# A change to a kernel

A Trainium2 kernel in Tile. Each change is traced through the code before it is run; then its result is given, and at the end why.

## The inputs

The reference program's inputs, by name, type and shape:

~~~text
x: float32 [64, 64, 256]
ctx_1024: float32 [64, 256, 256]
mask_BxS2_bf0: bool [64, 256]
L0_xattn_Wq: float32 [256, 256]
L0_xattn_bq: float32 [256]
L0_xattn_Wk: float32 [256, 256]
L0_xattn_bk: float32 [256]
L0_xattn_Wv: float32 [256, 256]
L0_xattn_bv: float32 [256]
L0_xattn_Wo: float32 [256, 256]
L0_xattn_bo: float32 [256]
L0_attn_Wq: float32 [256, 128]
L0_attn_Wk: float32 [256, 128]
L0_attn_Wg1: float32 [256, 16]
L0_attn_Wg2: float32 [16, 128]
L0_attn_Wv: float32 [256, 256]
L0_attn_Wg: float32 [256, 256]
L0_attn_bg: float32 [256]
L0_attn_Wo: float32 [256, 256]
L0_ffn_shared_gate: float32 [256, 704]
L0_ffn_shared_up: float32 [256, 704]
L0_ffn_shared_down: float32 [704, 256]
L0_ffn_routed_gate: float32 [7, 256, 704]
L0_ffn_routed_up: float32 [7, 256, 704]
L0_ffn_routed_down: float32 [7, 704, 256]
L0_ffn_Wr: float32 [256, 7]
L0_ffn_routing_bias: float32 [7]
~~~

## The kernel

This version passes the check below. Parts that the changes do not touch are left out, as marked.

~~~python
from contextlib import ExitStack
import numpy as np
import concourse.bass as bass
import concourse.tile as tile
from concourse import mybir
from concourse._compat import with_exitstack
F32 = mybir.dt.float32
U8 = mybir.dt.uint8
U32 = mybir.dt.uint32
I32 = mybir.dt.int32
F32R = mybir.dt.float32r
BF16 = mybir.dt.bfloat16
AF = mybir.ActivationFunctionType
ALU = mybir.AluOpType
PSUM = bass.MemoryType.PSUM
DRAM = bass.MemoryType.DRAM
P = 128
D = 256
NB = 64
SQ = 64
SK = 256
H = 16
TB = 512
NBLK = NB * SQ // TB
NT = TB // P
BPB = TB // SQ
HID = 704
TT = 384
NTT = TT // P
NTILE = (2 * NB * SQ + 7 * (TT - 1)) // TT
SHARED_FIRST = 4
WK = 2 * HID
WCOLS = 2 * WK + 6 * D
# ... lines 34 to 36 left out
_CONST = [
    ("ident", P), ("rope", 3 * SK), ("causal", SK), ("iota", 8), ("mean", P), ("head", H),
    ("red", P + 8), ("ltri", P), ("tile_no", 64), ("slot_no", P + 1),
]
_AT, _W = {}, 0
# ... lines 42 to 44 left out
def _constants():
    p = np.arange(P)
    c = {}
    c["ident"] = np.eye(P)
    inv = (np.float32(1.0) / np.float32(10000.0) ** (np.arange(0, 16, 2, dtype=np.float32) / np.float32(16))).astype(np.float32)
    t = (np.arange(SK, dtype=np.float32)[None, :] * inv[:, None]).astype(np.float32)
    cos, sin = np.cos(t)[(p // 8) % 8], np.sin(t)[(p // 8) % 8]
    c["rope"] = np.concatenate([-sin, cos, sin], 1)
    i = (p % SQ)[:, None]
    j = np.arange(SK)[None, :]
    c["causal"] = np.where(j - i >= SK - SQ + 1, NEG, 0.0)
    c["iota"] = np.broadcast_to(np.arange(8)[None, :], (P, 8))
    c["mean"] = ((p // 8)[:, None] == (p // 8)[None, :]) / 16.0
    c["head"] = ((p // 8)[:, None] == np.arange(H)[None, :]) / 16.0
    c["red"] = np.arange(P + 8)[None, :] == (p // 8 * 8 + 7)[:, None]
# ... lines 60 to 65 left out
def perceiver_layer(ctx: ExitStack, tc: tile.TileContext, a: dict, out: bass.AP):
    nc = tc.nc
    x = a["x"]
    keep = ctx.enter_context(tc.tile_pool(name="keep", bufs=1))
    def const(pool, name):
        lo, hi = _AT[name]
        t = pool.tile([P, hi - lo], F32, tag=f"c_{name}", name=f"c_{name}")
        nc.sync.dma_start(t, a["const"][:, lo:hi])
        return t
    def rows(pool, name, k=2):
        src = a[name]
        t = pool.tile([P, k, src.shape[1]], F32, tag=f"w_{name}", name=f"w_{name}")
        nc.sync.dma_start(t, src.rearrange("(k p) n -> p k n", p=P))
# ... lines 79 to 83 left out
    def spread(pool, name):
        n = a[name].shape[0]
        t = pool.tile([P, n], F32, tag=f"s_{name}", name=f"s_{name}")
        nc.sync.dma_start(t, a[name].unsqueeze(0).to_broadcast([P, n]))
        return t
    ident = const(keep, "ident")
    eps = keep.tile([P, 1], F32, tag="eps", name="eps")
    nc.vector.memset(eps, EPS)
    dr = ctx.enter_context(tc.tile_pool(name="dram", bufs=1, space=DRAM))
    xn_d = dr.tile([NB * SQ, D], F32, tag="xn_d", name="xn_d")
    xs_d = dr.tile([NB * SQ, D], F32, tag="xs_d", name="xs_d")
    tiles = lambda t, lo, n: t[lo * P : (lo + n) * P, :].rearrange("(t p) d -> p t d", p=P)
    NG = NB * SQ // P
    logit = keep.tile([P, NG, 8], F32, tag="logit", name="logit")
    def split(hi, lo, src, eng):
        nc.scalar.copy(hi, src)
        eng.tensor_sub(lo, src, hi.bitcast(F32))
    half = keep.tile([P, NT], F32, tag="half", name="half")
    nc.vector.memset(half, -0.5)
    def layernorm(xb, xn, sb):
        st = sb.tile([P, NT, 6], F32, tag="ln_st", name="ln_st", bufs=2)
        mv = sb.tile([P, NT, 2], F32, tag="ln_mv", name="ln_mv", bufs=2)
        rs = sb.tile([P, NT], F32, tag="ln_rs", name="ln_rs", bufs=2)
        for t in range(NT):
            nc.vector.bn_stats(st[:, t, :], xb[:, t, :])
            nc.vector.bn_aggr(mv[:, t, :], st[:, t, :])
        nc.vector.tensor_scalar_add(rs, mv[:, :, 1], EPS)
        nc.gpsimd.tensor_tensor(rs, rs, half, ALU.pow)
        for t in range(NT):
            nc.vector.tensor_scalar(
                xn[:, t, :], xb[:, t, :], mv[:, t, 0:1], rs[:, t : t + 1], ALU.subtract, ALU.mult
            )
    with ExitStack() as mix:
        cw = mix.enter_context(tc.tile_pool(name="mixw", bufs=1))
        sb = mix.enter_context(tc.tile_pool(name="mix", bufs=1))
        ps = mix.enter_context(tc.tile_pool(name="mixps", bufs=2, space=PSUM))
        dm = mix.enter_context(tc.tile_pool(name="mixdram", bufs=2, space=DRAM))
        def parts(shape, tag, pool=sb, bufs=None):
            kw = {} if bufs is None else {"bufs": bufs}
            return tuple(
                pool.tile(shape, F32R, tag=f"{tag}_{s}", name=f"{tag}_{s}", **kw) for s in "hl"
            )
        def weight(name, k=2):
            n = a[name].shape[1]
# ... lines 128 to 134 stand in the diff
            return w
        def project(pt, w, cols, xT):
            i = 0
            for k in range(2):
                for u, v in ((0, 0), (1, 0), (0, 1)):
                    nc.tensor.matmul(pt, w[u][:, k, cols], xT[v][:, k, :], start=(i == 0), stop=(i == 5))
                    i += 1
        def project_rows(pt, xT, cols, w, nk=2):
            i = 0
            for k in range(nk):
                for u, v in ((0, 0), (0, 1), (1, 0)):
                    nc.tensor.matmul(
                        pt, xT[u][:, k, cols], w[v][:, k, :], start=(i == 0), stop=(i == 3 * nk - 1)
# ... lines 148 to 180 stand in the diff
            nc.gpsimd.memset(t.bitcast(F32), 0.0)
        ctxs, cTs, vs, kds, qds = {}, {}, {}, {}, {}
        def load_ctx(bp):
            t = sb.tile([P, 2, 2 * SK], F32, tag="ctx", name="ctx")
            nc.sync.dma_start(t, a["ctxT"][bp])
            ctxs[bp] = t
        load_ctx(0)
# ... lines 188 to 210 stand in the diff
            if scale == 1.0:
                nc.gpsimd.tensor_sub(hl[1], T, hl[0].bitcast(F32))
            else:
# ... lines 214 to 219 stand in the diff
                        dst[i][par].rearrange("e r t -> r e t"), hl[i][par * 64 : par * 64 + 64].bitcast(F32)
                    )
# ... lines 222 to 230 stand in the diff
            cTs[bp] = cT
            for k in range(2):
# ... lines 233 to 260 stand in the diff
                    kd[part].rearrange("par e (f n) t -> (par e f) n t", n=8)[
# ... lines 262 to 268 stand in the diff
                        qs[32 * i + 16 * par : 32 * i + 16 * par + 16, :, par, :].bitcast(F32),
                        qds[blk][part][par].rearrange("e (f n) t -> (e f) n t", n=8)[
                            :, :, r * SQ : (r + 1) * SQ
                        ],
                    )
            pad = sb.tile([P, SK], U8, tag="pad", name="pad", bufs=3)
# ... lines 275 to 288 stand in the diff
            for i in range(2):
                n = 2 * g + i
                nc.tensor.matmul(
                    pt[:, i, :], qs[:, n].rearrange("p h q -> p (h q)"), ks[:, n, :],
                    start=True, stop=True,
                )
            for i in range(2):
                nc.vector.tensor_tensor_reduce(
                    out=pr[:, i, :], in0=pt[:, i, :], in1=neg, scale=-1.0, scalar=-NEG,
                    op0=ALU.add, op1=ALU.min, accum_out=mx[:, i : i + 1],
                )
            for i in range(2):
# ... lines 301 to 316 stand in the diff
                    nc.tensor.transpose(
                        pt[:, c2, i * P : (i + 1) * P], pr[:, i, c2 * P : (c2 + 1) * P], ident
# ... lines 319 to 324 stand in the diff
                        av[:, g % 2, :], v[:, c2, g * P : (g + 1) * P], pT[u][:, c2, :],
# ... lines 326 to 391 stand in the diff
            nc.scalar.activation(lt, pt, AF.Abs)
            nc.vector.tensor_scalar_min(g, pt, 0.0)
            nc.scalar.activation(lt, lt, AF.Exp, scale=-1.0)
            nc.scalar.activation(lt, lt, AF.Ln, bias=1.0)
# ... lines 396 to 450 stand in the diff
                        vt[:, t, :], sq[:, c, t * P : (t + 1) * P], hmean, start=(c == 0), stop=(c == 1)
                    )
            y, z, w = (one(t, 1, (P, NT, H)) for t in ("n_y", "n_z", "n_w"))
            nc.vector.tensor_scalar_add(z, vt, EPS)
            nc.scalar.activation(y, z, AF.Ln)
            nc.scalar.activation(y, y, AF.Exp, scale=-0.5)
            nc.vector.tensor_mul(w, y, y)
# ... lines 458 to 489 stand in the diff
                        pt[:, t, 0:7], xT[:, k, t * P : (t + 1) * P], wr[:, k, :],
                        start=(k == 0), stop=(k == 1),
                    )
            nc.vector.tensor_tensor(
# ... lines 494 to 504 stand in the diff
        mean, hmean, red = const(cw, "mean"), const(cw, "head"), const(cw, "red")
# ... lines 506 to 564 stand in the diff
        ps = moe.enter_context(tc.tile_pool(name="moeps", bufs=2, space=PSUM))
        dr = moe.enter_context(tc.tile_pool(name="moedram", bufs=1, space=DRAM))
        y_d = dr.tile([NTILE * TT, D], F32, tag="y_d", name="y_d")
        iota = const(wp, "iota")
        ltri = const(wp, "ltri")
        tile_no = const(wp, "tile_no")
        slot_no = const(wp, "slot_no")
        oh = [wp.tile([P, 7, NG], F32, tag=f"oh{c}", name=f"oh{c}") for c in range(2)]
        score = wp.tile([P, NG, 2], F32, tag="score", name="score")
        def route():
            nc.scalar.activation(logit[:, :, 0:7], logit[:, :, 0:7], AF.Sigmoid)
            nc.vector.memset(logit[:, :, 7:8], -1.0)
            at = sb.tile([P, NG, 2], F32, tag="at", name="at", bufs=1)
            top = sb.tile([P, NG, 8], F32, tag="top", name="top", bufs=1)
            idx = sb.tile([P, NG, 8], U32, tag="idx", name="idx", bufs=1)
            den = sb.tile([P, NG], F32, tag="den", name="den", bufs=1)
            for t in range(NG):
                nc.vector.max(top[:, t, :], logit[:, t, :])
                nc.vector.max_index(idx[:, t, :], top[:, t, :], logit[:, t, :])
            nc.vector.tensor_copy(at, idx[:, :, 0:2])
            nc.vector.tensor_add(den, top[:, :, 0], top[:, :, 1])
            nc.vector.reciprocal(den, den)
            nc.vector.tensor_tensor(
                score, top[:, :, 0:2], den.unsqueeze(2).to_broadcast([P, NG, 2]), ALU.mult
            )
            for c in range(2):
                nc.vector.tensor_tensor(
                    oh[c],
                    iota[:, 0:7].unsqueeze(2).to_broadcast([P, 7, NG]),
                    at[:, :, c].unsqueeze(1).to_broadcast([P, 7, NG]),
# ... lines 595 to 599 left out
        def dispatch():
            route()
            yield
            NE = 7 * NG
            one = lambda tag, shape, dt=F32: sb.tile(shape, dt, tag=tag, name=tag, bufs=1)
            any_ = one("d_any", [P, 7, NG])
            nc.vector.tensor_add(any_, oh[0], oh[1])
            anyb = one("d_anyb", [P, 7, NG], BF16)
            nc.vector.tensor_copy(anyb, any_)
            ltb = one("d_ltb", [P, P], BF16)
            nc.vector.tensor_copy(ltb, ltri)
            oneb = one("d_oneb", [P, P], BF16)
            nc.vector.memset(oneb, 1.0)
            flat = anyb.rearrange("p e g -> p (e g)")
            before = ps.tile([P, 7, NG], F32, tag="m", name="d_before")
            nc.tensor.matmul(before.rearrange("p e g -> p (e g)"), ltb, flat, start=True, stop=True)
            tot_ps = ps.tile([P, 7, NG], F32, tag="m", name="d_tot")
            nc.tensor.matmul(tot_ps.rearrange("p e g -> p (e g)"), oneb, flat, start=True, stop=True)
            tot = one("d_tots", [P, 7, NG])
            nc.scalar.copy(tot, tot_ps)
            yield
            keep1 = one("d_keep", [P, 7, NG])
            nc.vector.memset(keep1, 1.0)
            nc.vector.memset(keep1[:, :, 0:1], 0.0)
            incl = one("d_incl", [P, 7, NG])
            f2 = lambda t: t.rearrange("p e g -> p (e g)")
            nc.vector.tensor_tensor_scan(f2(incl), f2(keep1), f2(tot), 0.0, ALU.mult, ALU.add)
            pos = one("d_pos", [P, 7, NG])
            nc.vector.tensor_sub(pos, incl, tot)
            nc.vector.tensor_add(pos, pos, before)
            KT = NB * SQ // TT + 1
            cmp = one("d_cmp", [P, 7, KT])
            nc.vector.tensor_tensor(
                cmp, incl[:, :, NG - 1 : NG].to_broadcast([P, 7, KT]),
                tile_no[:, 0:KT].unsqueeze(1).to_broadcast([P, 7, KT]), ALU.is_gt,
            )
            nt = one("d_nt", [P, 7])
            nc.vector.tensor_reduce(nt, cmp, mybir.AxisListType.X, ALU.add)
            end = one("d_end", [P, 7])
            nc.vector.memset(keep1[:, 0, 0:7], 1.0)
            nc.vector.tensor_tensor_scan(end, keep1[:, 0, 0:7], nt, 0.0, ALU.mult, ALU.add)
            base = one("d_base", [P, 7])
            nc.vector.tensor_sub(base, end, nt)
            nc.vector.tensor_scalar_mul(base, base, float(TT))
            nc.vector.tensor_tensor(pos, pos, base.unsqueeze(2).to_broadcast([P, 7, NG]), ALU.add)
            yield
            ends = one("d_ends", [1, NTILE, 7])
            nc.vector.tensor_tensor(
                ends, end[0:1, :].unsqueeze(1).to_broadcast([1, NTILE, 7]),
                slot_no[0:1, 0:NTILE].unsqueeze(2).to_broadcast([1, NTILE, 7]), ALU.is_le,
            )
            expf = one("d_expf", [1, NTILE])
# ... lines 652 to 654 left out
            posf = one("d_posf", [P, 2, NG])
            for c in range(2):
                t = one("d_sel", [P, 7, NG])
# ... lines 658 to 662 left out
            lo_u, hi_u = one("d_lou", [P, 2, NG], U32), one("d_hiu", [P, 2, NG], U32)
            nc.vector.tensor_single_scalar(lo_u, posU, P - 1, ALU.bitwise_and)
            nc.vector.tensor_single_scalar(hi_u, posU, 7, ALU.logical_shift_right)
            lo, hi = one("d_lo", [P, 2, NG]), one("d_hi", [P, 2, NG])
            nc.vector.tensor_copy(lo, lo_u)
            nc.vector.tensor_copy(hi, hi_u)
            yield
            NS = NTILE * TT // P
            tok = ps.tile([P, 2, NS], F32, tag="m", name="d_tok")
            for c in range(2):
                for g in range(NG):
                    at_lo = sb.tile([P, P], BF16, tag="d_atlo", name="d_atlo", bufs=4)
                    at_hi = sb.tile([P, 2, NS], BF16, tag="d_athi", name="d_athi", bufs=4)
                    nc.vector.tensor_scalar(
                        at_lo, slot_no[:, 0:P], lo[:, c, g : g + 1], None, ALU.is_equal
                    )
                    nc.vector.tensor_scalar(
                        at_hi[:, 0, :], slot_no[:, 0:NS], hi[:, c, g : g + 1], slot_no[:, P : P + 1],
                        ALU.is_equal, ALU.mult,
                    )
                    nc.vector.tensor_scalar(
                        at_hi[:, 1, :], slot_no[:, 0:NS], hi[:, c, g : g + 1], float(g),
                        ALU.is_equal, ALU.mult,
# ... lines 686 to 690 left out
                    if g % 4 == 3:
                        yield
            tokf = one("d_tokf", [P, NS])
# ... lines 694 to 696 left out
            yield
        def weights(src):
            hi = sb.tile([P, WCOLS], F32R, tag="w_hi", name="w_hi")
            lo = sb.tile([P, WCOLS], F32R, tag="w_lo", name="w_lo")
            st = []
            for i in range(3):
                n = WCUT[i + 1] - WCUT[i]
                t = sb.tile([P, n], F32, tag=f"w_st{i}", name=f"w_st{i}", bufs=1)
                nc.sync.dma_start(t, src[:, WCUT[i] : WCUT[i + 1]])
                st.append(t)
            def split():
                for i in range(3):
                    n = WCUT[i + 1] - WCUT[i]
                    for j in range(2):
                        s = slice(j * (n // 2), (j + 1) * (n // 2))
                        d = slice(WCUT[i] + s.start, WCUT[i] + s.stop)
                        nc.scalar.copy(hi[:, d], st[i][:, s])
                        nc.vector.tensor_sub(lo[:, d], st[i][:, s], hi[:, d].bitcast(F32))
                        yield
            return hi, lo, split()
        def rows_T(r, nt):
# ... lines 718 to 720 left out
            for k in range(2):
                pt = ps.tile([P, TT], F32, tag="m", name="x_ps")
                for t in range(nt):
                    nc.tensor.transpose(pt[:, t * P : (t + 1) * P], r[t][:, k * P : (k + 1) * P], ident)
                nc.scalar.copy(xh[:, k, 0:n], pt[:, 0:n])
                nc.vector.tensor_sub(xl[:, k, 0:n], pt[:, 0:n], xh[:, k, 0:n].bitcast(F32))
            return xh, xl
        def hidden(w, x, n):
            (wh, wl), (xh, xl) = w, x
            hh = sb.tile([P, 6, TT], F32R, tag="hh", name="hh")
            hl = sb.tile([P, 5, TT], F32R, tag="hl", name="hl")
            def project(pt, at):
                i = 0
                for k in range(2):
                    o = slice(k * WK + at, k * WK + at + P)
                    for a_, b_ in ((wh, xh), (wl, xh), (wh, xl)):
                        nc.tensor.matmul(
                            pt[:, 0:n], a_[:, o], b_[:, k, 0:n], start=(i == 0), stop=(i == 5)
                        )
                        i += 1
            for c in range(5):
                pg = ps.tile([P, TT], F32, tag="pg", name="pg")
                pu = ps.tile([P, TT], F32, tag="pu", name="pu")
                project(pg, c * P)
                project(pu, 640 + c * P)
                h = sb.tile([P, TT], F32, tag="h", name="h")
                nc.scalar.activation(h[:, 0:n], pg[:, 0:n], AF.Silu)
                nc.vector.tensor_mul(h[:, 0:n], h[:, 0:n], pu[:, 0:n])
                nc.scalar.copy(hh[:, c, 0:n], h[:, 0:n])
                nc.vector.tensor_sub(hl[:, c, 0:n], h[:, 0:n], hh[:, c, 0:n].bitcast(F32))
                yield hh, hl
            pm = ps.tile([P, TT], F32, tag="pg", name="pg")
            project(pm, 1280)
            h = sb.tile([P, TT], F32, tag="h", name="h")
            lo64, hi64 = slice(0, 64), slice(64, P)
            nc.scalar.activation(h[lo64, 0:n], pm[hi64, 0:n], AF.Silu)
            nc.vector.tensor_mul(h[lo64, 0:n], h[lo64, 0:n], pm[lo64, 0:n])
            nc.scalar.copy(hh[lo64, 5, 0:n], h[lo64, 0:n])
            nc.vector.tensor_sub(hh[hi64, 5, 0:n], h[lo64, 0:n], hh[lo64, 5, 0:n].bitcast(F32))
            yield hh, hl
        def down(w, h, nt, sink):
            (wh, wl), (hh, hl) = w, h
            for t0 in range(0, nt, 2):
                m = min(2, nt - t0)
                po = ps.tile([P, 2, D], F32, tag="po", name="po")
                for t in range(t0, t0 + m):
                    cols = slice(t * P, (t + 1) * P)
                    for c in range(5):
                        o = slice(2 * WK + c * D, 2 * WK + (c + 1) * D)
                        nc.tensor.matmul(po[:, t - t0, :], hh[:, c, cols], wh[:, o], start=(c == 0), stop=False)
                        nc.tensor.matmul(po[:, t - t0, :], hh[:, c, cols], wl[:, o], start=False, stop=False)
                        nc.tensor.matmul(po[:, t - t0, :], hl[:, c, cols], wh[:, o], start=False, stop=False)
                    o = slice(2 * WK + 5 * D, 2 * WK + 6 * D)
# ... lines 774 to 776 left out
        def finish(g, m, y):
            xb = sb.tile([P, 2, D], F32, tag="xb", name="xb", bufs=3)
            nc.sync.dma_start(xb[:, 0:m, :], tiles(xs_d, g, m))
            nc.vector.tensor_tensor(xb[:, 0:m, :], xb[:, 0:m, :], y, ALU.add)
            for i in range(m):
                for c in range(2):
                    yg = sb.tile([P, D], F32, tag="yg", name="yg", bufs=6)
# ... lines 784 to 787 left out
                    nc.vector.scalar_tensor_tensor(
                        xb[:, i, :], yg, score[:, g + i, c : c + 1], xb[:, i, :], ALU.mult, ALU.add
                    )
            nc.sync.dma_start(tiles(out, g, m), xb[:, 0:m, :])
        def shared_tile(t0, nt, first):
            r = sb.tile([P, NTT, D], F32, tag="rows", name="rows", bufs=2)
            nc.sync.dma_start(r[:, 0:nt, :], tiles(xn_d, t0, nt))
            def sink(t, m, po):
                if first:
                    ys = wp.tile([P, 2, D], F32, tag=f"ys{t0 + t}", name="ys")
                    nc.scalar.copy(ys[:, 0:m, :], po[:, 0:m, :])
                    early.append((t0 + t, m, ys[:, 0:m, :]))
# ... lines 800 to 803 left out
        def routed_tile(i):
            r = sb.tile([P, NTT, D], F32, tag="rows", name="rows", bufs=2)
# ... lines 806 to 811 left out
            y = sb.tile([P, NTT, D], F32, tag="y", name="y")
            def sink(t, m, po):
                nc.scalar.copy(y[:, t : t + m, :], po[:, 0:m, :])
# ... lines 815 to 820 left out
        shared = [(lo, hi - lo) for lo, hi in zip(cut, cut[1:]) if hi > lo]
# ... lines 822 to 826 left out
        def load_weights(j):
            kind, x, _ = jobs[j]
# ... lines 829 to 832 left out
        def load_rows(j):
            kind, x, _ = jobs[j]
            return shared_tile(*x, j < len(first)) if kind == "s" else routed_tile(x)
        side = dispatch()
        w_now, *_ = [load_weights(0)]
        for _ in w_now[2]:
            pass
        rows_now = load_rows(0)
        x_now = rows_T(rows_now[0], len(rows_now[0]))
        late = None
        nxt_w = nxt_rows = None
        for j, (kind, x, _) in enumerate(jobs):
            nt = len(rows_now[0])
            if j == len(first) - 1:
                for _ in side:
                    pass
# ... lines 849 to 852 left out
            for c, h in enumerate(hidden(w_now[:2], x_now, nt * P)):
                if j < len(first) - 1:
                    next(side, None)
                if c == 1 and late is not None:
                    down(*late)
                if nxt_w is not None:
                    next(nxt_w[2], None)
                if c == 4 and j + 1 < len(jobs):
                    x_next = rows_T(nxt_rows[0], len(nxt_rows[0]))
            late = (w_now[:2], h, nt, rows_now[1])
            if kind == "s" and j > len(first) + NTILE and early:
                for _ in range(2):
                    if early:
                        finish(*early.pop(0))
            if nxt_w is not None:
                for _ in nxt_w[2]:
                    pass
                w_now = nxt_w
            rows_now, x_now = nxt_rows, x_next
        down(*late)
        for e in early:
            finish(*e)
def _laid_out(v):
    f = {k: np.asarray(t) for k, t in v.items()}
    eo = lambda t: t.reshape(-1, 8, 2, 8, 2).transpose(0, 4, 2, 3, 1).reshape(-1, D)
    he = lambda t: t.reshape(-1, H, 2, 8).transpose(0, 2, 1, 3).reshape(-1, D)
    col = lambda t: t.reshape(2, P).T
    def expert(g, u, d):
# ... lines 881 to 883 left out
        d = np.concatenate([d, d[:, 640:]], 1).reshape(n, 6, P, D).transpose(0, 2, 1, 3)
        return np.concatenate([gu, d.reshape(n, P, 6 * D)], 2)
    L = {
        "x": f["x"].reshape(NB * SQ, D),
        "ctxT": f["ctx_1024"].reshape(NB // 2, 2 * SK, 2, P).transpose(0, 3, 2, 1),
# ... lines 889 to 893 left out
        "xa_Wo": np.repeat(f["L0_xattn_Wo"].reshape(H, 1, 16, D), 2, 1).reshape(2 * D, D),
        "at_Wq": f["L0_attn_Wq"], "at_Wk": f["L0_attn_Wk"],
        "at_Wg1T": f["L0_attn_Wg1"].T, "at_Wg2": f["L0_attn_Wg2"],
# ... lines 897 to 922 left out
~~~

## The check

Each version is built for the chip and then run in the instruction-level simulator with its race detector on. The run must end, and the outputs must be finite and agree with the reference within bounds. A version can fail by a data race, a semaphore race, a deadlock, NaN or inf, wrong values, a read of memory that it has not written, or a refusal by the build. The simulator fills memory that was never written with NaN and refuses most reads of bytes that still belong to an earlier tile. Tile gives a tile its slot at its first write; tiles of one tag take their slots in the order in which the code first writes them, while other ready work may be reordered; a deadlock over slots is found when the kernel is built. The race detector takes semaphore waits and drains, with what follows from them, as order. Queue order serves between TensorE's matmuls and transposes, except in the row-tile case below; on another engine it does not order a compute instruction's write after an earlier compute instruction's read, whatever the distance. It also counts as data races, when nothing orders them, two engines on one PSUM bank and 32-partition quadrant, reads included; two matmuls from different row tiles of one tiling mode into one bank and quadrant; and two Pool instructions in which different Q7 cores both read or both write the same 16 partitions, the cores being counted from each operand's start partition. A wait on an engine's compute instruction covers its earlier compute instructions. Most reads of SBUF or PSUM bytes last written under another tensor's name are refused, padding included.

## Change 1, to the kernel above

~~~diff
--- before.py
+++ after.py
@@ -128,7 +128,7 @@
             w = parts([P, k, n], f"w_{name}", cw)
             src = a[name].rearrange("(k p) n -> p k n", p=P)
             for i in range(0, k, 2):
-                t = sb.tile([P, 2, D], F32, tag="oU", name="w_st", bufs=2)
+                t = sb.tile([P, 2, D], F32, tag="oU", name="w_st", bufs=3)
                 s = t[:, :, 0:n]
                 nc.sync.dma_start(s, src[:, i : i + 2, :])
                 split(w[0][:, i : i + 2, :], w[1][:, i : i + 2, :], s, nc.vector)
@@ -148,33 +148,29 @@
                     )
                     i += 1
         xs = {}
-        def load_x(blk):
-            xs[blk] = sb.tile([P, NT, D], F32, tag="xr", name="xr", bufs=3)
-            nc.sync.dma_start(xs[blk], tiles(x, blk * NT, NT))
-        def normed_T(xb, parts_=True, xn=None):
-            if xn is None:
-                xn = sb.tile([P, NT, D], F32, tag="xn", name="xn")
-                layernorm(xb, xn, sb)
+        def normed_T(xn, parts_=True):
             if parts_:
                 xT = parts([P, 2, TB], "xT")
             else:
-                xT = sb.tile([P, 2, TB], F32, tag="t2", name="xT")
+                xT = sb.tile([P, 2, TB], F32, tag="l_o", name="xT")
             for k in range(2):
-                pt = ps.tile([P, TB], F32, tag="g", name="ln_ps")
+                pt = ps.tile([P, TB], F32, tag="l", name="ln_ps", bufs=LB)
                 for t in range(NT):
                     nc.tensor.transpose(pt[:, t * P : (t + 1) * P], xn[:, t, k * P : (k + 1) * P], ident)
                 if parts_:
                     split(xT[0][:, k, :], xT[1][:, k, :], pt, nc.vector)
                 else:
                     nc.scalar.copy(xT[:, k, :], pt)
+                yield 1
             return xT
-        load_x(0)
         wq = weight("xa_Wq")
         bq = column(cw, "xa_bq")
         bk = column(cw, "xa_bk")
         rtab = const(cw, "rope")
-        kst = [cw.tile([P, 8, SK], F32R, tag=f"kst{i}", name=f"kst{i}") for i in range(2)]
-        qst = [cw.tile([P, 8, 2, SQ], F32R, tag=f"qst{i}", name=f"qst{i}") for i in range(2)]
+        KB, LB = 1, 1
+        NST = 2
+        kst = [cw.tile([P, 8, SK], F32R, tag=f"kst{i}", name=f"kst{i}") for i in range(NST)]
+        qst = [cw.tile([P, 8, 2, SQ], F32R, tag=f"qst{i}", name=f"qst{i}") for i in range(NST)]
         for t in kst:
             nc.gpsimd.memset(t.bitcast(F32), 0.0)
         for t in qst:
@@ -188,23 +184,21 @@
         wk = weight("xa_Wk")
         wv = weight("xa_Wv")
         causal = const(cw, "causal")
-        def rope(w, b, xT, n, scale, dst):
+        def rope(w, b, xT, n, scale, dst, tag):
             r = TB // n
-            pts = []
-            for g in range(2):
-                pt = ps.tile([P, TB], F32, tag="g", name="qk_ps")
-                project(pt, w, slice(g * P, (g + 1) * P), xT)
-                pts.append(pt)
             T = sb.tile([P, 2, TB], F32, tag="T", name="T")
             t2 = sb.tile([P, 2, TB], F32, tag="t2", name="t2")
             v3 = lambda t: t.rearrange("p (r n) -> p r n", n=n)
             for g, (o, d) in enumerate(((SK, T), (0, t2))):
+                pt = ps.tile([P, TB], F32, tag=tag, name="qk_ps", bufs=KB if tag == "kv" else LB)
+                project(pt, w, slice(g * P, (g + 1) * P), xT)
                 for e in range(2):
                     nc.vector.scalar_tensor_tensor(
-                        v3(d[:, e, :]), v3(pts[g]), b[:, g : g + 1],
+                        v3(d[:, e, :]), v3(pt), b[:, g : g + 1],
                         rtab[:, o + e * SK : o + e * SK + n].unsqueeze(1).to_broadcast([P, r, n]),
                         ALU.add, ALU.mult,
                     )
+                yield 1
             nc.gpsimd.tensor_add(T, T, t2)
             hl = parts([P, 2, TB], "nat")
             nc.scalar.mul(hl[0], T, scale)
@@ -214,6 +208,7 @@
                 nc.vector.scalar_tensor_tensor(
                     hl[1], T, scale, hl[0].bitcast(F32), ALU.mult, ALU.subtract
                 )
+            yield 2
             for i in range(2):
                 for par in range(2):
                     nc.sync.dma_start(
@@ -222,9 +217,14 @@
         def stack(tag):
             return [dm.tile([2, 2, 64, TB], F32, tag=f"{tag}{i}", name=f"{tag}{i}") for i in range(2)]
         def queries(blk):
-            xT = normed_T(xs[blk])
+            xn = sb.tile([P, NT, D], F32, tag="xn", name="xn")
+            nc.sync.dma_start(xn, tiles(x, blk * NT, NT))
+            yield 2
+            layernorm(xn, xn, sb)
+            yield 2
+            xT = yield from normed_T(xn)
             qds[blk] = stack("qd")
-            rope(wq, bq, xT, SQ, 0.25, qds[blk])
+            yield from rope(wq, bq, xT, SQ, 0.25, qds[blk], "l")
         def keys(bp):
             c = ctxs.pop(bp)
             cT = parts([P, 2, 2 * SK], "ctx", bufs=2)
@@ -233,28 +233,27 @@
                 split(cT[0][:, k, :], cT[1][:, k, :], c[:, k, :], nc.gpsimd)
             if bp + 1 < NB // 2:
                 load_ctx(bp + 1)
-            yield
+            yield 2
             kds[bp] = stack("kd")
-            rope(wk, bk, cT, SK, 1.0, kds[bp])
-            yield
+            yield from rope(wk, bk, cT, SK, 1.0, kds[bp], "kv")
         def values(bp):
             cT = cTs.pop(bp)
             for b in range(2):
                 v = sb.tile([P, 2, 2 * D], F32R, tag="v", name="v", bufs=3)
-                pt = ps.tile([P, 2, D], F32, tag="g", name="v_ps")
+                vs[2 * bp + b] = v
+                pt = ps.tile([P, 2, D], F32, tag="kv", name="v_ps", bufs=KB)
                 for c2 in range(2):
                     i = 2 * b + c2
                     project_rows(pt[:, c2, :], cT, slice(i * P, (i + 1) * P), wv)
                 v4 = v.rearrange("p c (h s d) -> p c h s d", s=2, d=16)
                 p4 = pt.rearrange("p c (h d) -> p c h d", d=16)
                 split(v4[:, :, :, 0, :], v4[:, :, :, 1, :], p4, nc.vector)
-                vs[2 * bp + b] = v
-                yield
+                yield 3
         sums, outs, probs = {}, {}, {}
         def scores_begin(b):
             blk, r = divmod(b, BPB)
             kd = kds[b // 2]
-            ks = kst[b % 2]
+            ks = kst[b % NST]
             for i, part in enumerate((0, 0, 1)):
                 nc.sync.dma_start(
                     ks[32 * i : 32 * i + 32].bitcast(F32),
@@ -262,7 +261,7 @@
                         :, :, (b % 2) * SK : (b % 2 + 1) * SK
                     ],
                 )
-            qs = qst[b % 2]
+            qs = qst[b % NST]
             for i, part in enumerate((0, 1, 0)):
                 for par in range(2):
                     nc.sync.dma_start(
@@ -275,14 +274,14 @@
             nc.sync.dma_start(pad, a["mask"][b : b + 1, :].to_broadcast([P, SK]))
             neg = sb.tile([P, SK], F32, tag="neg", name="neg", bufs=2)
             nc.vector.scalar_tensor_tensor(neg, pad, NEG, causal, ALU.mult, ALU.min)
-            if b % 4 == 0:
-                sums[b // 4] = sb.tile([P, 8, 4], F32, tag="sm", name="sm", bufs=2)
-                outs[b // 4] = sb.tile([P, 4, 4, SQ], F32, tag="oU", name="oU", bufs=2)
+            if b % 2 == 0:
+                sums[b // 2] = sb.tile([P, 8, 2], F32, tag="sm", name="sm", bufs=3)
+                outs[b // 2] = sb.tile([P, 4, 2, SQ], F32, tag="oU", name="oU", bufs=3)
             probs[b] = (neg, {})
         def scores_part(b, g):
             neg, prs = probs[b]
-            sm = sums[b // 4]
-            ks, qs = kst[b % 2], qst[b % 2]
+            sm = sums[b // 2]
+            ks, qs = kst[b % NST], qst[b % NST]
             pt = ps.tile([P, 2, SK], F32, tag="sc", name="sc_ps")
             pr = sb.tile([P, 2, SK], F32, tag="pr", name="pr", bufs=4)
             mx = sb.tile([P, 2], F32, tag="mx", name="mx", bufs=4)
@@ -301,16 +300,12 @@
                 n = 2 * g + i
                 nc.scalar.activation(
                     pr[:, i, :], pr[:, i, :], AF.Exp, bias=mx[:, i : i + 1], scale=-1.0,
-                    accum_out=sm[:, n, b % 4 : b % 4 + 1],
+                    accum_out=sm[:, n, b % 2 : b % 2 + 1],
                 )
             prs[g] = pr
-        avs = {}
-        def values_part(b, g):
+        avs, pTs = {}, {}
+        def transpose_part(b, g):
             pr = probs[b][1].pop(g)
-            v = vs[b]
-            if g % 2 == 0:
-                avs[b] = ps.tile([P, 2, SK], F32, tag="av", name="av_ps", bufs=1)
-            av = avs[b]
             pt = ps.tile([P, 2, SK], F32, tag="pt", name="pt_ps")
             for c2 in range(2):
                 for i in range(2):
@@ -319,6 +314,12 @@
                     )
             pT = parts([P, 2, SK], "pT", bufs=2)
             split(pT[0], pT[1], pt, nc.vector)
+            pTs[b, g] = pT
+        def values_part(b, g):
+            v, pT = vs[b], pTs.pop((b, g))
+            if g % 2 == 0:
+                avs[b] = ps.tile([P, 2, SK], F32, tag="av", name="av_ps", bufs=1)
+            av = avs[b]
             for c2 in range(2):
                 for u in range(2):
                     nc.tensor.matmul(
@@ -326,66 +327,79 @@
                         start=(c2 == 0 and u == 0), stop=(c2 == 1 and u == 1),
                     )
             if g % 2 == 1:
-                oU = outs[b // 4]
+                oU = outs[b // 2]
                 for j in range(4):
                     p4 = slice(32 * j, 32 * j + 32)
-                    dst, src = oU[p4, g - 1 : g + 1, b % 4, :], av[p4, :, j * SQ : (j + 1) * SQ]
+                    dst, src = oU[p4, g - 1 : g + 1, b % 2, :], av[p4, :, j * SQ : (j + 1) * SQ]
                     if j % 2:
                         nc.vector.tensor_copy(dst, src)
                     else:
                         nc.scalar.copy(dst, src)
-        Rs = {}
-        def sums_out(h):
-            sm = sums.pop(h)
-            s2 = sm.rearrange("p n b -> p (n b)")
+        def attention_out(h):
+            blk, t = divmod(h, NT)
+            if t == 0:
+                xs[blk] = sb.tile([P, NT, D], F32, tag="xr", name="xr", bufs=2)
+            xb = xs[blk][:, t, :]
+            nc.sync.dma_start(xb, x[h * P : (h + 1) * P, :])
+            s2 = sums.pop(h).rearrange("p n b -> p (n b)")
             nc.vector.reciprocal(s2, s2)
-            pt = ps.tile([P, TB], F32, tag="g", name="sm_ps")
-            nc.tensor.transpose(pt[0:32, 0:P], s2, ident)
-            sT = sb.tile([32, P], F32, tag="sT", name="sT")
-            nc.scalar.copy(sT, pt[0:32, 0:P])
-            sd = dm.tile([2, 32, SQ], F32, tag="sd", name="sd")
+            pt = ps.tile([P, TB], F32, tag="l", name="sm_ps", bufs=LB)
+            nc.tensor.transpose(pt[0:16, 0:P], s2, ident)
+            sT = sb.tile([16, P], F32, tag="sT", name="sT")
+            nc.scalar.copy(sT, pt[0:16, 0:P])
+            sd = dm.tile([2, 16, SQ], F32, tag="sd", name="sd")
             nc.sync.dma_start(sd.rearrange("h n q -> n h q"), sT.rearrange("n (h q) -> n h q", h=2))
-            R = sb.tile([P, 4, 4 * SQ], F32, tag="R", name="R")
+            R = sb.tile([P, 4, 2 * SQ], F32, tag="R", name="R", bufs=2)
             for j in range(4):
-                src = sd[j % 2].rearrange("(g i b) q -> g i (b q)", i=2, b=4)[:, j // 2, :]
+                src = sd[j % 2].rearrange("(g i b) q -> g i (b q)", i=2, b=2)[:, j // 2, :]
                 nc.sync.dma_start(
-                    R[32 * j : 32 * j + 32], src.unsqueeze(0).to_broadcast([32, 4, 4 * SQ])
+                    R[32 * j : 32 * j + 32], src.unsqueeze(0).to_broadcast([32, 4, 2 * SQ])
                 )
-            Rs[h] = R
-        def attention_out(h):
-            blk, half_ = divmod(h, 2)
+            yield 3
+            nc.gpsimd.tensor_add(xb, xb, bo)
             oU = outs.pop(h).rearrange("p g b q -> p g (b q)")
-            nc.gpsimd.tensor_mul(oU, oU, Rs.pop(h))
-            on = parts([P, 4, 4 * SQ], "nat")
+            nc.gpsimd.tensor_mul(oU, oU, R)
+            on = parts([P, 4, P], "on")
             split(on[0], on[1], oU, nc.gpsimd)
-            pt = ps.tile([P, 2, D], F32, tag="g", name="o_ps")
-            for t in range(2):
-                project_rows(pt[:, t, :], on, slice(t * P, (t + 1) * P), wo, 4)
-            xb = xs[blk][:, 2 * half_ : 2 * half_ + 2, :]
-            nc.gpsimd.tensor_add(xb, xb, bo.unsqueeze(1).to_broadcast([P, 2, D]))
+            yield 2
+            pt = ps.tile([P, D], F32, tag="l", name="o_ps", bufs=LB)
+            project_rows(pt, on, slice(0, P), wo, 4)
             nc.vector.tensor_tensor(xb, xb, pt, ALU.add)
+            if t == NT - 1:
+                yield 1
+                spawn(linear_attention(blk))
         def linear_attention(blk):
             one = lambda tag, bufs=1, shape=(P, TB): sb.tile(list(shape), F32, tag=tag, name=tag, bufs=bufs)
-            psum = lambda n=P: ps.tile([n, TB], F32, tag="g", name="l_ps")
+            psum = lambda: ps.tile([P, TB], F32, tag="l", name="l_ps", bufs=LB)
+            two = lambda t: t.unsqueeze(1).to_broadcast([P, 2, TB])
             xb = xs.pop(blk)
-            xT = normed_T(xb)
-            yield
-            q, k = one("l_q"), one("l_k")
-            pt = psum()
-            project(pt, gwq, slice(0, P), xT)
-            nc.scalar.copy(q, pt)
-            pt = psum()
-            project(pt, gwk, slice(0, P), xT)
-            nc.scalar.mul(k, pt, 8 ** -0.5)
-            yield
-            v = one("xn", 1, (P, 2, TB))
+            xn = one("l_gate", 1, (P, NT, D))
+            layernorm(xb, xn, sb)
+            yield 2
+            xT = yield from normed_T(xn)
+            v = one("l_o", 1, (P, 2, TB))
             vd = dm.tile([2, P, TB], F32, tag="vd", name="vd")
             for c in range(2):
                 pt = psum()
                 project(pt, gwv, slice(c * P, (c + 1) * P), xT)
                 nc.scalar.copy(v[:, c, :], pt)
+                yield 1
             nc.sync.dma_start(vd.rearrange("c p t -> p c t"), v)
-            yield
+            k = one("l_k")
+            pt = psum()
+            project(pt, gwk, slice(0, P), xT)
+            nc.scalar.mul(k, pt, 8 ** -0.5)
+            yield 1
+            def load_v(i):
+                c, e = divmod(2 * i, 8)
+                vb = one("l_vb", 2, (P, 2, TB))
+                src = vd[c].rearrange("(h e) t -> h e t", e=8)[:, e : e + 2, :]
+                nc.sync.dma_start(
+                    vb.rearrange("p e t -> p (e t)"),
+                    src.rearrange("h e t -> h (e t)").unsqueeze(1).to_broadcast([H, 8, 2 * TB]),
+                )
+                return vb
+            vbs = {0: load_v(0)}
             pt = psum()
             project(pt, gw12, slice(0, P), xT)
             g, lt = one("l_g"), one("l_t")
@@ -396,55 +410,59 @@
             nc.vector.tensor_sub(g, g, lt)
             nc.scalar.activation(g, g, AF.Exp, scale=1.0 / 16.0)
             nc.vector.memset(g.rearrange("p (b s) -> p b s", s=SQ)[:, :, 0:1], 0.0)
-            yield
+            vbs[1] = load_v(1)
+            yield 1
+            q = one("l_q")
+            pt = psum()
+            project(pt, gwq, slice(0, P), xT)
+            nc.scalar.copy(q, pt)
+            yield 1
             gate = one("l_gate", 1, (P, 2, TB))
-            for c in range(2):
-                pt = psum()
-                project(pt, gwg, slice(c * P, (c + 1) * P), xT)
-                nc.scalar.activation(gate[:, c, :], pt, AF.Silu, bias=gbg[:, c : c + 1])
-            yield
             o = one("l_o", 1, (P, 2, TB))
-            acc, late = None, None
-            def reduce(i, qs):
+            acc, late = None, []
+            def reduce(i, s):
+                nonlocal acc
                 for j in range(2):
                     e = (2 * i + j) % 8
+                    if e == 0:
+                        acc = ps.tile([P, TB], F32, tag="o", name="l_acc", bufs=1)
                     nc.tensor.matmul(
-                        acc, red[:, 7 - e : 7 - e + P], qs[:, j, :], start=(e == 0), stop=(e == 7)
-                    )
-            two = lambda t: t.unsqueeze(1).to_broadcast([P, 2, TB])
+                        acc, red[:, 7 - e : 7 - e + P], s[:, j, :], start=(e == 0), stop=(e == 7)
+                    )
+                if i % 4 == 3:
+                    nc.scalar.copy(o[:, i // 4, :], acc)
             for i in range(8):
-                c, e = divmod(2 * i, 8)
-                vb = one("l_vb", 2, (P, 2, TB))
-                src = vd[c].rearrange("(h e) t -> h e t", e=8)[:, e : e + 2, :]
-                nc.sync.dma_start(
-                    vb.rearrange("p e t -> p (e t)"),
-                    src.rearrange("h e t -> h (e t)").unsqueeze(1).to_broadcast([H, 8, 2 * TB]),
-                )
+                vb = vbs.pop(i)
                 s = one("l_s", 2, (P, 2, TB))
                 nc.gpsimd.tensor_mul(s, vb, two(k))
+                if i + 2 < 8:
+                    vbs[i + 2] = load_v(i + 2)
+                if i < 2:
+                    pt = psum()
+                    project(pt, gwg, slice(i * P, (i + 1) * P), xT)
+                    nc.vector.tensor_scalar_add(gate[:, i, :], pt, gbg[:, i : i + 1])
+                if i == 2:
+                    nc.scalar.activation(gate, gate, AF.Silu)
                 for j in range(2):
                     nc.vector.tensor_tensor_scan(s[:, j, :], g, s[:, j, :], 0.0, ALU.mult, ALU.add)
                 nc.gpsimd.tensor_mul(s, s, two(q))
-                yield
-                if late is not None:
-                    reduce(*late)
-                    if late[0] == 3:
-                        nc.scalar.copy(o[:, 0, :], acc)
-                if e == 0:
-                    acc = ps.tile([P, TB], F32, tag="o", name="l_acc", bufs=1)
-                late = (i, s)
-                yield
-            reduce(*late)
-            nc.scalar.copy(o[:, 1, :], acc)
-            yield
+                yield 1
+                if late:
+                    reduce(*late.pop())
+                late.append((i, s))
+                yield 1 if i % 2 else 0
+            yield 1
+            reduce(*late.pop())
+            yield 1
             pt = psum()
             for c in range(2):
                 nc.tensor.matmul(pt, mean, o[:, c, :], start=(c == 0), stop=(c == 1))
             nc.vector.tensor_tensor(o, o, two(pt), ALU.subtract)
-            yield
             sq = one("l_s", 2, (P, 2, TB))
             nc.scalar.activation(sq, o, AF.Square)
-            vt = ps.tile([P, NT, H], F32, tag="g", name="var_ps")
+            nc.gpsimd.tensor_mul(o, o, gate)
+            yield 1
+            vt = ps.tile([P, NT, H], F32, tag="l", name="var_ps", bufs=LB)
             for t in range(NT):
                 for c in range(2):
                     nc.tensor.matmul(
@@ -458,32 +476,31 @@
             nc.vector.tensor_mul(w, w, z)
             nc.vector.tensor_scalar(w, w, -0.5, 1.5, ALU.mult, ALU.add)
             nc.vector.tensor_mul(y, y, w)
-            yield
-            nc.gpsimd.tensor_mul(o, o, gate)
             ye = one("l_t", 1, (P, NT, P))
             nc.vector.tensor_copy(
                 ye.rearrange("p t (h e) -> p t h e", e=8), y.unsqueeze(3).to_broadcast([P, NT, H, 8])
             )
+            yield 1
             pt = psum()
             for t in range(NT):
                 nc.tensor.transpose(pt[:, t * P : (t + 1) * P], ye[:, t, :], ident)
             nc.vector.tensor_tensor(o, o, two(pt), ALU.mult)
             oT = parts([P, 2, TB], "xT")
             split(oT[0], oT[1], o, nc.gpsimd)
-            yield
+            yield 1
             for h in range(2):
-                pt = ps.tile([P, 2, D], F32, tag="g", name="lo_ps")
+                pt = ps.tile([P, 2, D], F32, tag="l", name="lo_ps", bufs=LB)
                 for t in range(2):
                     project_rows(pt[:, t, :], oT, slice((2 * h + t) * P, (2 * h + t + 1) * P), gwo)
                 nc.vector.tensor_tensor(xb[:, 2 * h : 2 * h + 2, :], xb[:, 2 * h : 2 * h + 2, :], pt, ALU.add)
-            yield
+                yield 1
             nc.sync.dma_start(tiles(xs_d, blk * NT, NT), xb)
-            xn = one("xn", 1, (P, NT, D))
+            xn = one("l_gate", 1, (P, NT, D))
             layernorm(xb, xn, sb)
             nc.sync.dma_start(tiles(xn_d, blk * NT, NT), xn)
-            yield
-            xT = normed_T(None, False, xn)
-            pt = ps.tile([P, NT, 8], F32, tag="g", name="r_ps")
+            yield 1
+            xT = yield from normed_T(xn, False)
+            pt = ps.tile([P, NT, 8], F32, tag="l", name="r_ps", bufs=LB)
             for t in range(NT):
                 for k in range(2):
                     nc.tensor.matmul(
@@ -494,11 +511,22 @@
                 logit[:, blk * NT : (blk + 1) * NT, 0:7], pt[:, :, 0:7],
                 rb.unsqueeze(1).to_broadcast([P, NT, 7]), ALU.mult,
             )
-            yield
-        queries(0)
-        for f in (keys(0), values(0), keys(1)):
-            for _ in f:
-                pass
+        running, now = [], 0
+        def spawn(steps):
+            running.append([now, steps])
+        def run_due():
+            for r in list(running):
+                while r[0] <= now:
+                    wait = next(r[1], None)
+                    if wait is None:
+                        running.remove(r)
+                        break
+                    r[0] += wait
+        def run_all(*steps):
+            for f in steps:
+                for _ in f:
+                    pass
+        run_all(queries(0), keys(0), values(0), keys(1))
         wo = weight("xa_Wo", 4)
         gwq, gwk, gwv, gwg, gwo = (weight(f"at_{n}") for n in ("Wq", "Wk", "Wv", "Wg", "Wo"))
         gbg = column(cw, "at_bg")
@@ -506,59 +534,52 @@
         wr = rows(cw, "ff_Wr")
         rb = spread(cw, "ff_rb")
         gw12 = parts([P, 2, P], "w_g12", cw)
-        g1 = sb.tile([16, D], F32, tag="oU", name="g1", bufs=2)
-        g2 = sb.tile([16, P], F32, tag="oU", name="g2", bufs=2)
+        g1 = sb.tile([16, D], F32, tag="oU", name="g1", bufs=3)
+        g2 = sb.tile([16, P], F32, tag="oU", name="g2", bufs=3)
         nc.sync.dma_start(g1, a["at_Wg1T"])
         nc.sync.dma_start(g2, a["at_Wg2"])
-        pt = ps.tile([P, 2, P], F32, tag="g", name="g12_ps")
+        pt = ps.tile([P, 2, P], F32, tag="l", name="g12_ps", bufs=LB)
         for k in range(2):
             nc.tensor.matmul(pt[:, k, :], g1[:, k * P : (k + 1) * P], g2, start=True, stop=True)
         split(gw12[0], gw12[1], pt, nc.vector)
         bo = spread(cw, "xa_bo")
         bv = column(cw, "xa_bv")
-        wos = sb.tile([P, 2, D], F32, tag="oU", name="w_st", bufs=2)
+        wos = sb.tile([P, 2, D], F32, tag="oU", name="w_st", bufs=3)
         nc.sync.dma_start(wos, a["xa_Wo1"].rearrange("(k p) n -> p k n", p=P))
-        bvb = sb.tile([P, 2, P], F32, tag="oU", name="bvb", bufs=2)
+        bvb = sb.tile([P, 2, P], F32, tag="oU", name="bvb", bufs=3)
         nc.vector.tensor_copy(bvb, bv.unsqueeze(2).to_broadcast([P, 2, P]))
-        pt = ps.tile([P, D], F32, tag="g", name="bo_ps")
+        pt = ps.tile([P, D], F32, tag="l", name="bo_ps", bufs=LB)
         for k in range(2):
             nc.tensor.matmul(pt, bvb[:, k, :], wos[:, k, :], start=(k == 0), stop=(k == 1))
         nc.vector.tensor_tensor(bo, bo, pt, ALU.add)
-        lin = iter(())
-        kv = []
         scores_begin(0)
-        for b in range(NB + 2):
+        for b in range(NB + 1):
             if b + 1 < NB:
                 scores_begin(b + 1)
-            if b < NB:
-                if b % BPB == 1 and b // BPB + 1 < NBLK:
-                    load_x(b // BPB + 1)
-                if b % 2 == 0:
-                    for f in kv:
-                        for _ in f:
-                            pass
-                    kv = [f(b // 2 + n) for f, n in ((keys, 2), (values, 1)) if b // 2 + n < NB // 2]
+            if b % 2 == 0 and b < NB:
+                for f, n in ((keys, 2), (values, 1)):
+                    if b // 2 + n < NB // 2:
+                        spawn(f(b // 2 + n))
+            if b % BPB == 3 and b // BPB + 1 < NBLK:
+                spawn(queries(b // BPB + 1))
             for g in range(4):
+                now += 1
                 if b < NB:
                     scores_part(b, g)
-                if 0 < b <= NB:
-                    values_part(b - 1, g)
-                next(lin, None)
-                if g % 2 == 0:
-                    for f in kv:
-                        next(f, None)
-            if 0 < b <= NB and b % 4 == 0:
-                sums_out(b // 4 - 1)
-            if b > 1 and b % 4 == 1:
-                attention_out(b // 4 - 1)
-                if b % BPB == 1:
-                    for _ in lin:
-                        pass
-                    lin = linear_attention(b // BPB - 1)
-            if b % BPB == 4 and b // BPB + 1 < NBLK:
-                queries(b // BPB + 1)
-        for _ in lin:
-            pass
+                if b > 0:
+                    transpose_part(b - 1, g)
+                    if g > 0:
+                        values_part(b - 1, g - 1)
+                if g == 0 and b > 1:
+                    values_part(b - 2, 3)
+                    if b % 2 == 1:
+                        spawn(attention_out((b - 3) // 2))
+                run_due()
+        values_part(NB - 1, 3)
+        spawn(attention_out(NB // 2 - 1))
+        while running:
+            now += 1
+            run_due()
     with ExitStack() as moe:
         wp = moe.enter_context(tc.tile_pool(name="moew", bufs=1))
         sb = moe.enter_context(tc.tile_pool(name="moe", bufs=2))
~~~

### Trace

1. Hunks in order.
- `weight`, `g1`, `g2`, `wos`, `bvb`: tag "oU" goes to bufs=3.
- `normed_T` becomes a generator on PSUM tag "l" (`LB`=1); the plain `xT` moves to tag "l_o".
- `KB, LB = 1, 1`, `NST = 2`.
- `rope`: one `pt` per g, on tag "kv" or "l"; yields added.
- `queries`: loads `xn` itself and normalises in place.
- `keys`, `values`: weighted yields, tag "kv".
- `sm` and `oU` cover pairs of batches, bufs=3.
- `transpose_part` is split from `values_part`.
- `attention_out` absorbs `sums_out`; "xr" bufs=2, "R" bufs=2, new "on"; it spawns `linear_attention`.
- `linear_attention`: `xn` on "l_gate", `v` on "l_o", `load_v` prefetch, gate inside the loop.
- New scheduler `spawn`/`run_due` and a new main loop.

2. PSUM banks. Before: g 2, sc 2, pt 2, av 1, o 1 = 8. After: l 1, kv 1, sc 2, pt 2, av 1, o 1 = 8. Each tile is at most 2 KiB. `LB` is bound before any generator first runs.

3. SBUF per partition. xr goes 12 to 8 KiB, R stays 4 (2×2), oU goes 8 to 6. "on" adds two parts of [P,4,P], 4 KiB. l_gate and l_o stay 4 KiB each. The net change is −2 KiB.

4. Clock. Batch b, group g has now = 4b+g+1. `spawn` precedes `now += 1` for keys, values and queries, so their start is 4b, and the first `run_due` at 4b+1 sees them one tick late. A generator that yields 0 continues, since `wait is None` is false.

5. Keys. `keys(bp)` is spawned at b=2bp−4, r0=4b. Split at 4b+1 (r0 4b+2), `stack` and rope g0 at 4b+2, g1 at 4b+3, `hl` at 4b+4 (r0 4b+6), DMAs at 4b+6. The first reader is `scores_begin(b+4)`, traced before 4b+13. "kd" lies in the DRAM pool `dm`. `kds[bp]` is written at 4b+6; the last reader of `kds[bp-2]`, `scores_begin(b+1)`, was traced at the start of b. No cycle forms.

6. Values. `values(bp)` is spawned at b=2bp−2. `vs[b+2]` is written at 4b+1, `vs[b+3]` at 4b+3. "v" has 3 slots, and first writes follow code order. With b=0: vs0 and vs1 come from the prologue, vs2 takes the third slot at now 1, and vs3 at now 3 needs the slot of vs0. Is vs0 released by then? Its readers are `values_part(0, g-1)` at now 6, 7, 8 and `values_part(0, 3)` at now 9. So the write of vs3 is traced before the readers of the slot it needs, and the scheduler must move later work ahead of it. In the passing code vs3 was written at b=0, g=2, also before `values_part(0, ·)` at b=1, so such a wait alone is survivable. The question is whether the readers depend on something held by the blocked write.

7. What the blocked split holds. The write of vs3 is `split(v4..., p4, nc.vector)`, which reads `pt` of tag "kv", bufs=1. At now 3 the running list order is keys(2), values(1). So "kv" is used in this order: v_ps(vs2) at 1, keys g0 at 2, keys g1 at 3, v_ps(vs3) at 3. v_ps(vs3) holds the only "kv" bank until vs0 is released. The next "kv" user is v_ps(vs4) at now 9, b=2, after `values_part(0, 3)`. The readers of vs0 need `pT`, `pr`, "sc", "pt", "av" and `oU`, none on "kv". `scores_part(0)` and `(1)` need kds[0] from the prologue. The wait resolves.

8. Middle trip, b=2. vs4 at now 9 needs the slot of vs1, read at now 10 to 13. vs5 at now 11 needs vs2, read at 14 to 17. v_ps(vs4) holds "kv" until the now-13 work runs. keys(3) g0 and g1 queue behind it, then v_ps(vs5) holds it until the now-17 work. kds[3] is needed by `scores_begin(6)` at now 21, after those releases. `values_part(2, ·)` needs scores of batch 2 (kds[1]) and "sm"/"oU" slots, which wait for no `attention_out` yet. Keys' `T` and `t2` (bufs=1) are written at g0 and g1 and read after g1, which is delayed to the now-13 work only. In general vs(b+2) waits on batch b−1 and vs(b+3) on batch b; neither needs keys(b/2+2).

9. T/t2/nat between queries and keys. `queries` is spawned at b=8k+3, r0=4b: load 4b+1, layernorm 4b+2, transposes 4b+4, 4b+5, rope g0 4b+6, g1 4b+7, `hl` 4b+8, DMAs 4b+10. Keys spawned at b'=b+1 has r0=4b+4: split at 4b+5, g0 at 4b+6, g1 at 4b+7, `hl` at 4b+8, DMAs at 4b+10. The ticks coincide. With b=3: both allocate `T` and `t2` at now 18, queries first since it was spawned earlier.
- Now 18: queries writes Tq. Keys projects into "kv", and its write of Tk waits for Tq's release.
- Now 19: queries writes t2q; keys' t2k waits.
- Now 20: `tensor_add(T, T, t2)` and `hl` of queries read Tq and release it. `hl` needs "nat", whose earlier tenant keys(3) finished at now 14.
Queries depends on "l", "xT", "xn", not on "kv" or Tk. Tk then proceeds, and keys' "nat" waits for the DMAs of queries at now 22, which depend only on queries' `hl`. The order resolves by reordering.

10. "xT" parts (bufs=1) between queries and `linear_attention`. Block 0 ends with h=3, spawned at b=9, now 37: steps at 37, 40, 42, spawn at 43. The list copy delays the first run to 44 with r0=43. Layernorm 44 (r0 45), transposes 45, 46, v 47, 48, k 49, g 50, q 51, loop i=0 at 52. The gate projections are the last `xT` reads: i=0 at 52, `yield 0` at 53 runs i=1 at 53. `queries(2)` is spawned at b=11: layernorm 46, `normed_T` at 48 and 49. Its `xT` is therefore first written at now 48, while the `xT` of linear attention is still read through now 53.

11. Does that wait close? At now 48 the list order is linear attention (spawned 43), then queries (spawned 44). Queries takes `pt = ps.tile(..., tag="l", name="ln_ps", bufs=LB)`, the transposes write it, and `split(xT[0][:, k, :], xT[1][:, k, :], pt, nc.vector)` must read it into the new `xT`. That slot frees only after `project(pt, gwk, ..., xT)` at now 49 and the projections through 53. Those write `psum()` tiles of tag "l", traced after ln_ps, and tiles of one tag are first written in code order. "l" has one slot, held by ln_ps until the split runs. The cycle is: split waits for "xT"; "xT" waits for the k projection; the k projection waits for "l"; "l" waits for the split. `parts` passes no `bufs`, and pool "mix" has bufs=1. The cycle is certain.

12. Remaining places, briefly. Indices of `sd`: row n·2+b with n=2g+i matches "(g i b)", b=2. `gate` on "l_gate" is written after `xn`'s transposes, and `o` on "l_o" after the `vd` store. `outs[h]` is complete at `values_part(b-2, 3)` just before the spawn. These would matter only after a build.

13. Weighing. The waits in steps 6 to 9 resolve by reordering. Step 11 gives a slot cycle between "l" and "xT" at now 48, independent of schedule. A deadlock over slots is found when the kernel is built, before any run, so deadlock is the expected first failure.

Verdict before the run: it deadlocks (chance of passing: 4 in 100).

### Result

The version deadlocked.

~~~text
DeadlockException: Deadlock detected!
Tile xr_3904 (needed by I-3905, InstDMACopy from kernel.py::343) is waiting for a slot of tag 'xr' (without tag= or offset=, a tile's tag is its name) of pool 'mix' (bufs=2); all of that tag's slots are held by xr_2234, xr_828.
Tile xn_3902 (needed by I-3903, InstDMACopy from kernel.py::221) is waiting for a slot of tag 'xn' (without tag= or offset=, a tile's tag is its name) of pool 'mix' (bufs=1); all of that tag's slots are held by xn_2232.
Tile l_ps_2422 (needed by I-2423, InstMatmult from kernel.py::140) is waiting for a slot of tag 'l' of pool 'mixps' (bufs=1); all of that tag's slots are held by ln_ps_2368.
Tile xT_h_2366 (needed by I-2373, InstTensorCopy from kernel.py::99) is waiting for a slot of tag 'xT_h' (without tag= or offset=, a tile's tag is its name) of pool 'mix' (bufs=1); all of that tag's slots are held by xT_h_2223.
Tile l_vb_2640 (needed by I-2641, InstDMACopy from kernel.py::397) is waiting for a slot of tag 'l_vb' (without tag= or offset=, a tile's tag is its name) of pool 'mix' (bufs=2); all of that tag's slots are held by l_vb_2484, l_vb_2502.
Tile ctx_2885 (needed by I-2886, InstDMACopy from kernel.py::181) is waiting for a slot of tag 'ctx' (without tag= or offset=, a tile's tag is its name) of pool 'mix' (bufs=1); all of that tag's slots are held by ctx_2443.
Tile qk_ps_2588 (needed by I-2589, InstMatmult from kernel.py::140) is waiting for a slot of tag 'kv' of pool 'mixps' (bufs=1); all of that tag's slots are held by qk_ps_2535.
Tile ctx_h_2879 (needed by I-2881, InstTensorCopy from kernel.py::99) is waiting for a slot of tag 'ctx_h' (without tag= or offset=, a tile's tag is its name) of pool 'mix' (bufs=2); all of that tag's slots are held by ctx_h_2011, ctx_h_2437.
[cut]
~~~

## Trying a fix

Step 11 of the trace found this cycle: `xT_h_2366` is the queries part waiting for `xT_h_2223` of linear attention; `ln_ps_2368` holds "l" meanwhile, and `l_ps_2422` is the k projection behind it. The cut message's other waits shown fit as followers. A repair must start queries' transposes after tick 53.

~~~diff
--- before.py
+++ after.py
@@ -222,5 +222,5 @@
             yield 2
             layernorm(xn, xn, sb)
-            yield 2
+            yield 4
             xT = yield from normed_T(xn)
             qds[blk] = stack("qd")
@@ -561,5 +561,5 @@
                     if b // 2 + n < NB // 2:
                         spawn(f(b // 2 + n))
-            if b % BPB == 3 and b // BPB + 1 < NBLK:
+            if b % BPB == 4 and b // BPB + 1 < NBLK:
                 spawn(queries(b // BPB + 1))
             for g in range(4):
~~~

For queries(2), "xT" is first written at 54, after the last gate projection at 53, and read by 57, before `oT` at 68. The stores to `qds` come at 60, just before `scores_begin(16)`. Queries precedes keys(7) in the list, so "T" at 58 and "nat" at 60 change hands in code order. No space is added. The margins are one tick or less; a hidden later fault remains possible. Chance of passing: 82 in 100.

The patched version passed the check.

The pass confirms that the moved start and longer wait together break the cycle; neither hunk ran alone, nor was the patched version run on a chip. For the check, it cures the fault: the transposes of `queries(2)` come six ticks later, at 54, still between steps of linear attention. "A repair must start" is too strong: linear attention runs first at tick 53, so transposes traced later in that tick would not close this cycle either. A separate tag for that `xT` would also break it, but its 8 KiB more per partition would have to be freed elsewhere. In the forecast, "keys(7)" should be keys(9), spawned at b=14.

## Why change 1 failed

The rule comes from the check: a tile gets its slot at its first write, and tiles of one tag are first written in code order. A later writer that waits for such a slot therefore must not hold the last slot of another tag that the earlier tile's remaining readers still need.

Before the change, the last read of the `xT` of block 0 was the fifth step of `lin`, at b=11, g=0, and `queries(2)` was traced whole at the end of b=12.

On a chip. The build stops while the instructions are being ordered, so no program exists and nothing reaches a chip.

The trace in hindsight. Steps 10 and 11 decided it, and the failed build names their cycle. One number is off: step 8 puts `scores_begin(6)` at now 21, but it is traced at the top of b=5 with `now` still 20, which is still after the reads at 13 and 17. The patched version builds and agrees with the reference, so the waits on "v" and "kv" of steps 6 to 8 resolve there, and the indices of step 12 hold. The collision on "T" in step 9 belongs to the old start of `queries`; the patch moves it, so the pass does not test that step.

To carry over. When generators are newly interleaved by ticks, list each tag that two of them share and whose slots can run out, with the ticks of first write and last read. An overlap deadlocks if the later writer, until it gets its slot, holds the last slot of another tag, such as a one-slot PSUM tag, that the earlier tile's remaining readers still need, directly or through other waits.
